# A change to a kernel

A Trainium2 kernel in raw Bass. Each change is traced through the code before it is run; then its result is given, and at the end why.

## The inputs

From the reference program:

~~~python
kernel_name = 'mk_xattn_ffn_d1_seqx_r4_a66b46'
~~~

The reference program's inputs, by name, type and shape:

~~~text
x: float32 [2, 1024, 256]
ctx_1024: float32 [2, 154, 256]
L0_xattn_proj_q: float32 [16, 256, 64]
L0_xattn_bias_q: float32 [1, 16, 1, 64]
L0_xattn_proj_k: float32 [16, 256, 64]
L0_xattn_bias_k: float32 [1, 16, 1, 64]
L0_xattn_proj_v: float32 [16, 256, 64]
L0_xattn_bias_v: float32 [1, 16, 1, 64]
L0_xattn_w_out: float32 [256, 1024]
L0_ffn_w_gate: float32 [704, 256]
L0_ffn_w_up: float32 [704, 256]
L0_ffn_w_down: float32 [256, 704]
~~~

## The kernel

This version passes the check below. Parts that the changes do not touch are left out, as marked.

~~~python
from contextlib import ExitStack
import numpy as np
import concourse.bass as bass
from concourse import mybir
ALU = mybir.AluOpType
ACT = mybir.ActivationFunctionType
AX = mybir.AxisListType
F32 = mybir.dt.float32
F16 = mybir.dt.float16
I32 = mybir.dt.int32
P = 128
B, N, D = 2, 1024, 256
L = 154
H, DK = 16, 64
F = 704
BLOCK = 16
EPS = 1e-5
NEWTON = 3
LN_STEPS = 10 + 3 * NEWTON
KC = D // P
STEPS = N // P
PAIRS = H // 2
PW = 2 * L
QUADS = PAIRS // 2
QW = 2 * PW
SC = H * L
CHUNKS = -(-SC // P)
SCP = CHUNKS * P
GROUPS = CHUNKS // 4
W1 = 2 * F
W1T = W1 // P
GU = F // 2
FC = -(-F // P)
FP_ = FC * P
WALL = W1T * D + KC * F
W_STEPS = 6
WSLICE = WALL // W_STEPS
WS = 16.0
VWS = 1.0 / 16.0
VW_SCALE = WS * WS * VWS
LOGIT = 1.0 / (WS * WS * DK ** 0.5)
FS = 32.0
HS = 16.0
TURN_LAG = 3
DOWN_LAG = 4
MAGIC = 1.5 * 2.0 ** 22
SIXTH = float(np.float32(1) / np.float32(6))
BELOW = 1.0 - 2.0 ** -24
def shift(i, s, d):
    return i + (s + d) // 2, (s + d) % 2
def peeled(i, n):
    return isinstance(i, int) and i == n
def last_tile(i, s):
    return peeled(i, STEPS - 1) and s == 1
def exists(i):
    return not isinstance(i, int) or 0 <= i < STEPS
def wait(eng, sem, value):
    if not isinstance(value, int) or value > 0:
        eng.wait_ge(sem, value)
def step_of(t):
    return t // 2, t % 2
def steps(eng, body, first=1, last=STEPS - 1):
    for i in range(first):
        body(i)
    with eng.Fori(first, last) as i:
        body(i)
    for i in range(last, STEPS):
        body(i)
def xattn_ffn_kernel(nc, x, ctx_in, proj_q, bias_q, proj_k, bias_k, proj_v, bias_v, w_out,
                     w_gate, w_up, w_down, out):
    with ExitStack() as ctx:
        def sb(name, shape, dt):
            return ctx.enter_context(nc.sbuf_tensor(name, shape, dt))
        def sem(name):
            return ctx.enter_context(nc.semaphore(name))
        xs = sb("xs", [P, B, STEPS, D], F32)
        wq_h = sb("wq_h", [P, KC, H * DK], F16)
        wq_l = sb("wq_l", [P, KC, H * DK], F16)
        kbd_h = sb("kbd_h", [P, B, PAIRS, PW], F16)
        kbd_l = sb("kbd_l", [P, B, PAIRS, PW], F16)
        vw = sb("vw", [P, B, CHUNKS, 2 * D], F16)
        wot_h = sb("wot_h", [P, PAIRS, D], F16)
        wot_l = sb("wot_l", [P, PAIRS, D], F16)
        wffn = sb("wffn", [P, WALL], F32)
        ident = sb("ident", [P, P], F32)
        biasT = sb("biasT", [P, 3 * PAIRS], F32)
        stats = sb("stats", [P, B * STEPS, 6], F32)
        ln = sb("ln", [P, 11, B * STEPS], F32)
        MEAN, RSTD, MINUS_MEAN = 8, 9, 10
        xn = sb("xn", [P, B, D], F32)
        xnT_h = sb("xnT_h", [P, KC, B * P], F16)
        xnT_l = sb("xnT_l", [P, KC, B * P], F16)
        negmax = sb("negmax", [P, 2, H], F32)
        ebias = sb("ebias", [P, 2, H], F32)
        rsum = sb("rsum", [P, 2, H], F32)
        rinv = sb("rinv", [P, 2, H], F32)
        minus_magic = sb("minus_magic", [P, 1], F32)
        unused = sb("unused", [P, 2], F32)
        bias_rows = sb("bias_rows", [3 * PAIRS, P], F32)
        RAW = H * KC * DK
        arena = sb("arena", [P, 6 * RAW], F32)
        raw = {n: arena[:, j * RAW:(j + 1) * RAW] for j, n in enumerate("qkvo")}
        arena16 = arena[:, 4 * RAW:6 * RAW].bitcast(F16)
        wk_h, wk_l, wv_h, wv_l = (arena16[:, j * RAW:(j + 1) * RAW].rearrange("p (c n) -> p c n", c=KC)
                                  for j in range(4))
        q_h, q_l = (raw["q"].bitcast(F16)[:, j * RAW:(j + 1) * RAW]
                    .rearrange("p (a t) -> p a t", a=PAIRS) for j in range(2))
        prob = arena[:, RAW:RAW + 2 * SCP].rearrange("p (s n) -> p s n", s=2)
        PT0 = RAW + 2 * SCP
        pT = arena[:, PT0:PT0 + GROUPS * 512].bitcast(F16).rearrange("p (a g n) -> p a g n", a=2, g=GROUPS)
        QT0 = PT0 + GROUPS * 512
        assert QT0 + 2 * WSLICE <= 6 * RAW
        wtmp = [arena[:, QT0 + j * WSLICE:QT0 + (j + 1) * WSLICE] for j in range(2)]
        wtmp.append(sb("wtmp2", [P, WSLICE], F32)[:, :])
        arena2 = sb("arena2", [P, 4 * B * SCP], F16)
        vbd_h, vbd_l = (arena2[:, j * 2 * B * SCP:(j + 1) * 2 * B * SCP]
                        .rearrange("p (r b n) -> p r b n", r=2, b=B) for j in range(2))
        a2 = arena2[:, :].bitcast(F32)
        cursor = [0]
        def take(n):
            cursor[0] += n
            assert cursor[0] <= 2 * B * SCP
            return a2[:, cursor[0] - n:cursor[0]]
        w1_h, w1_l = (take(KC * W1 // 2).bitcast(F16).rearrange("p (c n) -> p c n", c=KC) for _ in range(2))
        wdT = take(FC * D).bitcast(F16).rearrange("p (c n) -> p c n", c=FC)
        hq = take(2 * FP_).rearrange("p (s n) -> p s n", s=2)
        hT_h, hT_l = (take(FP_).bitcast(F16).rearrange("p (s n) -> p s n", s=2) for _ in range(2))
        silu = take(F)
        mark = [RAW]
        def over(n):
            mark[0] += n
            assert mark[0] <= 6 * RAW
            return arena[:, mark[0] - n:mark[0]]
        x_tmp = tuple(over(2 * D) for _ in range(3))
        assert mark[0] <= RAW + SCP
        hid = over(2 * F).rearrange("p (s n) -> p s n", s=2)
        h_tmp = [tuple(over(F) for _ in range(3)) for _ in range(2)]
        y = take(2 * D).rearrange("p (s n) -> p s n", s=2)
        xq = take(2 * D).rearrange("p (s n) -> p s n", s=2)
        xnorm = take(2 * D).rearrange("p (s n) -> p s n", s=2)
        blk_w = sb("blk_w", [P, 3, F // BLOCK], F32)
        blk_h = sb("blk_h", [P, 2, 4, F // BLOCK], F32)
        blk_x = sb("blk_x", [P, 3, 2 * D // BLOCK], F32)
        vw16 = vw[:, B - 1].rearrange("p c n -> p (c n)")
        cT_h, cT_l = (vw16[:, j * KC * B * L:(j + 1) * KC * B * L].rearrange("p (c n) -> p c n", c=KC) for j in range(2))
        ctx_rows = vw16[0:L // 2, 2 * KC * B * L:2 * KC * B * L + 4 * B * D].bitcast(F32).rearrange("p (j d) -> p j d", j=2 * B)
        ps = ctx.enter_context(nc.psum_tensor("ps", [P, 8, 512], F32))
        T_BANK, O_BANK, Q_BANK = 4, 6, 7
        HT_BANK, D_BANK, XT_BANK = 4, 6, 7
        RING = 6
        ld_ctx, ld_k, ld_v, ld_o = sem("ld_ctx"), sem("ld_k"), sem("ld_v"), sem("ld_o")
        ld_x0, ld_x, ld_q, ld_ffn, ld_bias = sem("ld_x0"), sem("ld_x"), sem("ld_q"), sem("ld_ffn"), sem("ld_bias")
        ident_zero, ident_ready = sem("ident_zero"), sem("ident_ready")
        kbd_zero, vbd_zero, pad_zero = sem("kbd_zero"), sem("vbd_zero"), sem("pad_zero")
        bias_ready = sem("bias_ready")
        w_scaled, w_high, w_low = sem("w_scaled"), sem("w_high"), sem("w_low")
        job_mm, job_high, job_low = sem("job_mm"), sem("job_high"), sem("job_low")
        stats_done, ln_step = sem("stats_done"), sem("ln_step")
        xn_ready, xt_mm, xt_high, xt_low = sem("xn_ready"), sem("xt_mm"), sem("xt_high"), sem("xt_low")
        q_mm, q_high, q_low = sem("q_mm"), sem("q_high"), sem("q_low")
        scored, max_done, ebias_ready = sem("scored"), sem("max_done"), sem("ebias_ready")
        exp_done, rinv_ready, normed = sem("exp_done"), sem("rinv_ready"), sem("normed")
        pt_mm, pt_high, pt_low = sem("pt_mm"), sem("pt_high"), sem("pt_low")
        mixed, x1_ready = sem("mixed"), sem("x1_ready")
        wscaled, wvalued, wpower = sem("wscaled"), sem("wvalued"), sem("wpower")
        wmagic, wgrid = sem("wmagic"), sem("wgrid")
        wq_round, wq_done = sem("wq_round"), sem("wq_done")
        wt_mm, wt_high, wt_low, pad2_zero = sem("wt_mm"), sem("wt_high"), sem("wt_low"), sem("pad2_zero")
        xcentred, xnormed, xscaled, xvalued, xpower = sem("xcentred"), sem("xnormed"), sem("xscaled"), sem("xvalued"), sem("xpower")
        xmagic, xgrid, xq_round, xq_done = sem("xmagic"), sem("xgrid"), sem("xq_round"), sem("xq_done")
        xqt_mm, xqt_high, xqt_low = sem("xqt_mm"), sem("xqt_high"), sem("xqt_low")
        gu_mm, silu_done, hid_ready = sem("gu_mm"), sem("silu_done"), sem("hid_ready")
# ... lines 173 to 175 left out
        LAST_STEPS = 6
# ... lines 177 to 179 left out
        J_BIAS = 0
        J_CTX = 1
        J_K = J_CTX + KC
        J_WO = J_K + PAIRS
        J_V = J_WO + PAIRS // 2
        J_VW = J_V + PAIRS
        J_END = J_VW + B * CHUNKS // 2
        WT_JOBS = [("w1", c, j) for c in range(KC) for j in range(0, W1T, 4)] + \
                  [("wd", 0, j) for j in range(0, FC, 2)]
        W1_JOBS = KC * -(-W1T // 4)
        def jobs_of(g):
            return range(W1_JOBS * g // GROUPS, W1_JOBS * (g + 1) // GROUPS)
        def down_jobs(s):
            return (range(W1_JOBS, len(WT_JOBS) - 1), range(len(WT_JOBS) - 1, len(WT_JOBS)))[s]
        def wt_bank(n):
            return n % 4 if n < W1_JOBS else HT_BANK + n % 2
        def ht_bank(i, s):
            from_end = 2 * STEPS - (2 * i + s) if isinstance(i, int) else 0
            return {3: 0, 2: 2}.get(from_end, HT_BANK)
        def ht_banks(i, s):
            n = ht_bank(i, s)
            return ps[:, n:n + 2, :].rearrange("p a n -> p (a n)")[:, 0:FP_]
        J_B1 = J_VW + CHUNKS // 2
        def bank_of(n):
            return n % RING if n < J_B1 else 4 + (n - J_B1) % 4
        def bank(n):
            return ps[:, bank_of(n), :]
        def q_bank(i, j):
            return O_BANK + j % 2 if isinstance(i, int) and i == 0 else Q_BANK
        def pairs_of(c):
            return [p for p in range(PAIRS) if PW * p < P * (c + 1) and PW * (p + 1) > P * c]
        def spread(v):
            return v.unsqueeze(2).to_broadcast([P, v.shape[1], BLOCK])
        def blocks(v):
            return v.rearrange("p (b e) -> p b e", e=BLOCK)
        def both(v):
            return v.rearrange("p s n -> p (s n)")
        def by_chunk(name):
            return raw[name].rearrange("p (h c k) -> p c h k", c=KC, k=DK)
        def heads_of(part, c):
            return part[:, c].rearrange("p (h k) -> p h k", h=H)
        def last_quad(g):
            return min(QUADS - 1, (512 * g + 511) // QW)
# ... lines 223 to 226 left out
        def _(sp):
            sp.dma_start(ctx_rows, ctx_in.rearrange("b (s p) d -> p (b s) d", p=L // 2)).then_inc(ld_ctx, 16)
            for j, bias in enumerate((bias_q, bias_k, bias_v)):
                sp.dma_start(bias_rows[j * PAIRS:(j + 1) * PAIRS, :],
                             bias.rearrange("o (a u) z k -> (o a) (u z k)", u=2)).then_inc(ld_bias, 16)
            def load_proj(name, w, s):
                sp.dma_start(raw[name].rearrange("p (h n) -> p h n", h=H),
                             w.rearrange("h (p c) k -> p h (c k)", c=KC)).then_inc(s, 16)
# ... lines 235 to 249 left out
            def store(i):
                for s in range(B):
                    wait(sp, y_ready, 2 * i + s + 1)
                    sp.dma_start(out[s, bass.ds(i * P, P), :], y[:, s, :]).then_inc(stored[s], 16)
# ... lines 254 to 258 left out
        def _(pe):
            def three(o, a_h, a_l, b_h, b_l, start, stop):
                pe.matmul(o, a_h, b_h, start=start, stop=False)
                pe.matmul(o, a_h, b_l, start=False, stop=False)
                return pe.matmul(o, a_l, b_h, start=False, stop=stop)
            def free(n):
                before = [m for m in range(n) if bank_of(m) == bank_of(n)]
                if before:
                    wait(pe, job_low, before[-1] + 1)
            pe.wait_ge(ident_ready, 1)
            pe.wait_ge(ld_bias, 48)
            pe.transpose(bank(J_BIAS)[:, 0:3 * PAIRS], bias_rows[:, :],
                         ident[0:3 * PAIRS, 0:3 * PAIRS]).then_inc(job_mm, 1)
            pe.wait_ge(ld_ctx, 16)
            rows = ctx_rows.rearrange("p j (d c) -> p j c d", c=KC)
            for c in range(KC):
                for j in range(2 * B):
                    last = pe.transpose(bank(J_CTX + c)[:, j * L // 2:(j + 1) * L // 2], rows[:, j, c],
                                        ident[0:L // 2, 0:L // 2])
                last.then_inc(job_mm, 1)
            pe.wait_ge(job_low, J_CTX + KC)
            pe.wait_ge(w_low, 1)
            for p in range(PAIRS):
                free(J_K + p)
                for c in range(KC):
                    last = three(bank(J_K + p)[:, 0:B * L], wk_h[:, c, p * P:(p + 1) * P],
                                 wk_l[:, c, p * P:(p + 1) * P], cT_h[:, c], cT_l[:, c], c == 0, c == KC - 1)
                last.then_inc(job_mm, 1)
            pe.wait_ge(ld_o, 16)
            wo = raw["o"].rearrange("p (r n) -> p r n", r=KC)
            for j in range(PAIRS // 2):
                free(J_WO + j)
                for k in range(2):
                    for r in range(KC):
                        last = pe.transpose(bank(J_WO + j)[:, (2 * k + r) * P:(2 * k + r + 1) * P],
                                            wo[:, r, (2 * j + k) * P:(2 * j + k + 1) * P], ident[:, :])
                last.then_inc(job_mm, 1)
            def fold(n):
                free(n)
                b, j = divmod(n - J_VW, CHUNKS // 2)
                pe.wait_ge(job_low, J_V + pairs_of(2 * j + 1)[-1] + 1)
                for k in range(2):
                    c = 2 * j + k
                    o = bank(n)[:, k * D:(k + 1) * D]
                    heads = pairs_of(c)
                    for p in heads:
                        last = three(o, vbd_h[:, p % 2, b, c * P:(c + 1) * P], vbd_l[:, p % 2, b, c * P:(c + 1) * P],
                                     wot_h[:, p], wot_l[:, p], p == heads[0], p == heads[-1])
                last.then_inc(job_mm, 1)
            def turn_x(i):
                pe.wait_ge(xn_ready, i + 1)
                wait(pe, q_low, QUADS * i)
                v = xn[:, :, :].rearrange("p s (d c) -> p s c d", c=KC)
                for c in range(KC):
                    for s in range(B):
                        last = pe.transpose(ps[:, Q_BANK, (2 * c + s) * P:(2 * c + s + 1) * P], v[:, s, c], ident[:, :])
                last.then_inc(xt_mm, 1)
            def query(i, j):
                if j == 0:
                    pe.wait_ge(xt_low, i + 1)
                elif q_bank(i, j) == q_bank(i, j - 1):
                    pe.wait_ge(q_low, QUADS * i + j)
                else:
                    wait(pe, q_low, j - 1)
                for k in range(2):
                    p = 2 * j + k
                    for c in range(KC):
                        last = three(ps[:, q_bank(i, j), k * 256:(k + 1) * 256], wq_h[:, c, p * P:(p + 1) * P],
                                     wq_l[:, c, p * P:(p + 1) * P], xnT_h[:, c], xnT_l[:, c], c == 0, c == KC - 1)
                last.then_inc(q_mm, 1)
            def score(i, s, j):
                n = QUADS * (2 * i + s) + j
                if s == 0:
                    pe.wait_ge(q_low, QUADS * i + j + 1)
                wait(pe, exp_done, n - 1)
                for k in range(2):
                    p = 2 * j + k
                    last = three(ps[:, 2 * (j % 2) + k, 0:PW], q_h[:, p, s * P:(s + 1) * P], q_l[:, p, s * P:(s + 1) * P],
                                 kbd_h[:, s, p], kbd_l[:, s, p], True, True)
                last.then_inc(scored, 1)
            def turn_p(i, s, g):
                pe.wait_ge(normed, QUADS * (2 * i + s) + last_quad(g) + 1)
                wait(pe, pt_low, GROUPS * (2 * i + s) + g - 1)
                for k in range(4):
                    last = pe.transpose(ps[:, T_BANK + (s + g) % 2, k * P:(k + 1) * P],
                                        prob[:, s, g * 512 + k * P:g * 512 + (k + 1) * P], ident[:, :])
                last.then_inc(pt_mm, 1)
            def mix(i, s, g):
                if g == 0:
                    wait(pe, x1_ready, 2 * i + s)
                pe.wait_ge(pt_low, GROUPS * (2 * i + s) + g + 1)
                for k in range(4):
                    c = 4 * g + k
                    last = three(ps[:, O_BANK, 0:D], pT[:, 0, g, k * P:(k + 1) * P], pT[:, 1, g, k * P:(k + 1) * P],
                                 vw[:, s, c, 0:D], vw[:, s, c, D:2 * D], c == 0, c == CHUNKS - 1)
                last.then_inc(mixed, 1)
            def turn_weights(jobs):
                for n in jobs:
# ... lines 357 to 361 left out
                    if before: pe.wait_ge(wt_low, before[-1] + 1)
                    o = ps[:, wt_bank(n), :]
                    if kind == "w1":
                        for k in range(min(4, W1T - j0)):
# ... lines 366 to 390 left out
            for p in range(PAIRS):
                free(J_V + p)
                for c in range(KC):
                    last = three(bank(J_V + p)[:, 0:B * L], wv_h[:, c, p * P:(p + 1) * P],
                                 wv_l[:, c, p * P:(p + 1) * P], cT_h[:, c], cT_l[:, c], c == 0, c == KC - 1)
                last.then_inc(job_mm, 1)
            fold(J_VW)
            fold(J_VW + 1)
            pe.wait_ge(w_low, 3)
            for j in range(QUADS):
                query(0, j)
                fold(J_VW + 2 * j + 2)
                fold(J_VW + 2 * j + 3)
            pe.wait_ge(job_low, J_B1)
            score(0, 0, 0)
            score(0, 0, 1)
            pe.wait_ge(q_low, QUADS)
            for n in range(J_B1, J_END):
                fold(n)
                if n == J_B1 + 1: score(0, 0, 2)
                if n == J_B1 + 3: score(0, 0, 3)
            pe.wait_ge(job_low, J_END)
            steps(pe, attention)
            def turn_xq(i, s):
                t = 2 * i + s
                pe.wait_ge(xq_done, i + 1)
                wait(pe, xqt_low, t)
                for c in range(KC):
                    last = pe.transpose(ps[:, XT_BANK, c * P:(c + 1) * P], xq[:, s, c * P:(c + 1) * P], ident[:, :])
                last.then_inc(xqt_mm, 1)
            def gate_up(i, s):
                t = 2 * i + s
                pe.wait_ge(xqt_low, t + 1)
                wait(pe, hid_ready, t)
                for m in range(4):
                    for c in range(KC):
                        last = three(ps[:, m, 0:GU], xnT_h[:, c, s * P:(s + 1) * P], xnT_l[:, c, s * P:(s + 1) * P],
                                     w1_h[:, c, m * GU:(m + 1) * GU], w1_l[:, c, m * GU:(m + 1) * GU],
                                     c == 0, c == KC - 1)
                last.then_inc(gu_mm, 1)
            def turn_h(i, s):
# ... lines 432 to 440 left out
                for c in range(FC):
                    last = pe.transpose(ps[:, ht_bank(i, s) + c // 4, (c % 4) * P:(c % 4 + 1) * P],
                                        hq[:, s, c * P:(c + 1) * P], ident[:, :])
                last.then_inc(ht_mm, 1)
            def down(i, s):
                t = 2 * i + s
                pe.wait_ge(ht_low, t + 1)
                wait(pe, y_copied, t)
                for c in range(FC):
                    last = three(ps[:, D_BANK, 0:D], hT_h[:, s, c * P:(c + 1) * P], hT_l[:, s, c * P:(c + 1) * P],
                                 wdT[:, c, 0:D], wdT[:, c, D:2 * D], c == 0, c == FC - 1)
                last.then_inc(down_mm, 1)
            def ffn(i):
                for s in range(B):
                    turned, summed = shift(i, s, -TURN_LAG), shift(i, s, -DOWN_LAG)
                    gate_up(i, s)
                    if not (peeled(i, 0) and s == 0) and exists(shift(i, s, 1)[0]): turn_xq(*shift(i, s, 1))
                    if peeled(i, 0): turn_weights(down_jobs(s))
                    if peeled(i, 2) and s == 0: pe.wait_ge(wt_low, len(WT_JOBS))
                    if exists(summed[0]): down(*summed)
                    if exists(turned[0]): turn_h(*turned)
# ... lines 462 to 468 left out
            turn_h(*step_of(last - 2))
            down(*step_of(last - 3))
            turn_h(*step_of(last - 1))
            down(*step_of(last - 2))
            turn_h(*step_of(last))
            down(*step_of(last - 1))
            down(*step_of(last))
        @block.scalar
        def _(act):
            def split_proj(name, high, scale):
                for c in range(KC):
                    act.activation(heads_of(high, c), by_chunk(name)[:, c], ACT.Copy, scale=scale).then_inc(w_high, 1)
            for c in range(KC):
                act.wait_ge(job_mm, J_CTX + c + 1)
                act.activation(cT_h[:, c], bank(J_CTX + c)[:, 0:B * L], ACT.Copy).then_inc(job_high, 1)
            act.wait_ge(ld_k, 16)
            split_proj("k", wk_h, WS)
            act.wait_ge(bias_ready, 1)
            act.wait_ge(kbd_zero, 1)
            def heads_out(n, dst_h, col, bcol):
                act.wait_ge(job_mm, n + 1)
                for u in range(2):
                    r = slice(u * DK, (u + 1) * DK)
                    last = act.activation(dst_h[r, :, col + u * L:col + (u + 1) * L],
                                          bank(n)[r, 0:B * L].rearrange("p (b n) -> p b n", b=B),
                                          ACT.Identity, bias=biasT[r, bcol:bcol + 1])
                last.then_inc(job_high, 1)
            for p in range(PAIRS):
                heads_out(J_K + p, kbd_h[:, :, p, :], 0, PAIRS + p)
                if p == 2:
                    act.wait_ge(w_scaled, 1)
                    split_proj("v", wv_h, 1.0)
            for j in range(PAIRS // 2):
                act.wait_ge(job_mm, J_WO + j + 1)
                act.activation(wot_h[:, 2 * j:2 * j + 2].rearrange("p a d -> p (a d)"), bank(J_WO + j),
                               ACT.Copy, scale=WS).then_inc(job_high, 1)
            def x_high(i):
                act.wait_ge(xt_mm, i + 1)
                act.activation(xnT_h[:, :, :].rearrange("p c t -> p (c t)"), ps[:, Q_BANK, :], ACT.Copy).then_inc(xt_high, 1)
            x_high(0)
            act.wait_ge(vbd_zero, 1)
            for p in range(PAIRS):
                heads_out(J_V + p, vbd_h[:, p % 2], PW * p, 2 * PAIRS + p)
                if p == 2:
                    act.wait_ge(w_scaled, 2)
                    split_proj("q", wq_h, 1.0)
            def vw_high(n):
                b, j = divmod(n - J_VW, CHUNKS // 2)
                act.wait_ge(job_mm, n + 1)
                act.activation(vw[:, b, 2 * j:2 * j + 2, 0:D], bank(n).rearrange("p (k d) -> p k d", k=2), ACT.Copy,
                               scale=VWS).then_inc(job_high, 1)
            def q_high_part(i, j):
                act.wait_ge(q_mm, QUADS * i + j + 1)
                for k in range(2):
                    last = act.activation(q_h[:, 2 * j + k], ps[:, q_bank(i, j), k * 256:(k + 1) * 256], ACT.Identity,
                                          bias=biasT[:, 2 * j + k:2 * j + k + 1])
                last.then_inc(q_high, 1)
            def exps(i, s, j):
                act.wait_ge(ebias_ready, QUADS * (2 * i + s) + j + 1)
                for k in range(4):
                    h = 4 * j + k
                    last = act.activation(prob[:, s, h * L:(h + 1) * L],
                                          ps[:, 2 * (j % 2) + k // 2, (k % 2) * L:(k % 2 + 1) * L],
                                          ACT.Exp, bias=ebias[:, s, h:h + 1], scale=LOGIT,
                                          accum_out=rsum[:, s, h:h + 1])
                last.then_inc(exp_done, 1)
            def p_high(i, s, g):
                t = 2 * i + s
                act.wait_ge(pt_mm, GROUPS * t + g + 1)
                wait(act, mixed, GROUPS * (t - 1) + g + 1)
                act.activation(pT[:, 0, g, :], ps[:, T_BANK + (s + g) % 2, :], ACT.Copy).then_inc(pt_high, 1)
            def weights_high(jobs):
                for n in jobs:
                    kind, c, j0 = WT_JOBS[n]
                    act.wait_ge(wt_mm, n + 1)
                    o = ps[:, wt_bank(n), :]
                    if kind == "w1":
                        w = min(4, W1T - j0) * P
                        last = act.activation(w1_h[:, c, j0 * P:j0 * P + w], o[:, 0:w], ACT.Copy, scale=FS)
                    else:
                        for k in range(2):
# ... lines 550 to 552 left out
            def magic_h(i, s):
                t = 2 * i + s
                _, e, m = h_tmp[s]
                act.wait_ge(hpower, t + 1)
                act.activation(m, e, ACT.Relu, scale=MAGIC, bias=minus_magic[:, 0:1]).then_inc(hmagic, 1)
                act.wait_ge(hmagic, 2 * t + 1)
                act.activation(m, m, ACT.Copy, bias=MAGIC).then_inc(hmagic, 1)
            def normal_x(i):
                wait(act, xvalued, i)
                for s in range(B):
                    last = act.activation(xnorm[:, s], xs[:, s, bass.ds(i, 1), :].rearrange("p o d -> p (o d)"),
                                          ACT.Identity, bias=ln[:, MINUS_MEAN, bass.ds(s * STEPS + i, 1)])
                last.then_inc(xcentred, 1)
                act.wait_ge(xcentred, i + 1)
                for s in range(B):
                    last = act.activation(xnorm[:, s], xnorm[:, s], ACT.Copy,
                                          scale=ln[:, RSTD, bass.ds(s * STEPS + i, 1)])
                last.then_inc(xnormed, 1)
            def xq_high(i, s):
                act.wait_ge(xqt_mm, 2 * i + s + 1)
                act.activation(xnT_h[:, :, s * P:(s + 1) * P], ps[:, XT_BANK, 0:D].rearrange("p (c t) -> p c t", c=KC),
                               ACT.Copy).then_inc(xqt_high, 1)
            def attention(i):
# ... lines 576 to 595 left out
            act.activation(unused[:, 0:1], biasT[:, 0:1], ACT.Exp)
            act.wait_ge(pad_zero, 1)
            exps(0, 0, 0)
            for k in range(CHUNKS // 2):
# ... lines 600 to 602 left out
            def silu_gate(i, s):
                act.wait_ge(gu_mm, 2 * i + s + 1)
                act.activation(silu.rearrange("p (m n) -> p m n", m=2), ps[:, 0:2, 0:GU], ACT.Silu,
                               scale=1.0 / FS).then_inc(silu_done, 1)
            def h_high(i, s):
                act.wait_ge(ht_mm, 2 * i + s + 1)
                act.activation(hT_h[:, s], ht_banks(i, s),
                               ACT.Copy, scale=HS).then_inc(ht_high, 1)
            def y_copy(i, s):
                act.wait_ge(down_mm, 2 * i + s + 1)
                wait(act, stored[s], 16 * i)
                act.activation(y[:, s], ps[:, D_BANK, 0:D], ACT.Copy, scale=1.0 / (HS * FS)).then_inc(y_copied, 1)
            def ffn(i):
                for s in range(B):
                    turned, summed = shift(i, s, -TURN_LAG), shift(i, s, -DOWN_LAG)
                    silu_gate(i, s)
                    if not (peeled(i, 0) and s == 0) and exists(shift(i, s, 1)[0]): xq_high(*shift(i, s, 1))
                    if peeled(i, 0): weights_high(down_jobs(s))
                    if exists(shift(i, s, -1)[0]): magic_h(*shift(i, s, -1))
                    if exists(turned[0]): h_high(*turned)
                    if exists(summed[0]): y_copy(*summed)
                    if peeled(i, 2) and s == 1: act.wait_ge(ln_step, 4 * LN_STEPS)
                    if s == 0 and exists(i + 2): normal_x(i + 2)
# ... lines 626 to 642 left out
        def _(dve):
            dve.wait_ge(job_mm, J_BIAS + 1)
            dve.tensor_scalar(biasT[:, :], bank(J_BIAS)[:, 0:3 * PAIRS], WS, None, ALU.mult).then_inc(bias_ready, 1)
            dve.wait_ge(bias_ready, 1)
            dve.tensor_scalar(ln[:, 7, 0:1], biasT[:, 0:1], 1.0, None, ALU.mult).then_inc(job_low, 1)
            for c in range(KC):
                dve.wait_ge(job_high, c + 1)
                dve.tensor_tensor(cT_l[:, c], bank(J_CTX + c)[:, 0:B * L], cT_h[:, c], ALU.subtract).then_inc(job_low, 1)
            dve.wait_ge(ld_k, 16)
            for c in range(KC):
# ... lines 653 to 656 left out
            def row_stats(b, i):
                return dve.bn_stats(stats[:, bass.ds(b * STEPS + i, 1), :].rearrange("p o k -> p (o k)"),
                                    xs[:, b, bass.ds(i, 1), :].rearrange("p o d -> p (o d)"))
            def layernorm(t0, t1, base, parts=range(2 + NEWTON)):
                st = stats[:, :, :].rearrange("p (b t) k -> p k b t", b=B)[:, :, :, t0:t1]
                r = [ln[:, j].rearrange("p (b t) -> p b t", b=B)[:, :, t0:t1] for j in range(11)]
                step = [base + (0 if parts[0] == 0 else 8 if parts[0] == 1 else 10 + 3 * (parts[0] - 2))]
                def done(ins, last=True):
                    ins.then_inc(ln_step, 1)
                    step[0] += 1
                    if last:
                        dve.wait_ge(ln_step, step[0])
                if 0 in parts:
                    done(dve.tensor_tensor(r[0], st[:, 1], st[:, 4], ALU.add), False)
                    done(dve.tensor_tensor(r[1], st[:, 1], st[:, 4], ALU.subtract), False)
                    done(dve.tensor_tensor(r[2], st[:, 2], st[:, 5], ALU.add))
                    done(dve.tensor_scalar(r[MEAN], r[0], 0.5, None, ALU.mult), False)
                    done(dve.tensor_scalar(r[MINUS_MEAN], r[0], -0.5, None, ALU.mult), False)
                    done(dve.scalar_tensor_tensor(r[3], r[1], 0.25, r[1], ALU.mult, ALU.mult), False)
                    done(dve.tensor_scalar(r[4], r[2], 1.0 / D, EPS, ALU.mult, ALU.add))
                    done(dve.tensor_tensor(r[5], r[4], r[3], ALU.add))
                if 1 in parts:
                    done(dve.tensor_scalar(r[6].bitcast(I32), r[5].bitcast(I32), 1, None, ALU.logical_shift_right))
                    done(dve.tensor_scalar(r[RSTD].bitcast(I32), r[6].bitcast(I32), -1.0, float(0x5F375A00), ALU.mult, ALU.add))
                for k in range(NEWTON):
                    if 2 + k in parts:
                        done(dve.scalar_tensor_tensor(r[6], r[RSTD], -0.5, r[RSTD], ALU.mult, ALU.mult))
                        done(dve.tensor_tensor(r[7], r[6], r[5], ALU.mult))
                        done(dve.scalar_tensor_tensor(r[RSTD], r[7], 1.5, r[RSTD], ALU.add, ALU.mult))
                assert step[0] <= base + LN_STEPS
            def vw_low(n):
                c = 2 * ((n - J_VW) % (CHUNKS // 2))
                b = (n - J_VW) // (CHUNKS // 2)
                dve.wait_ge(job_high, n)
                dve.scalar_tensor_tensor(vw[:, b, c:c + 2, D:2 * D], bank(n).rearrange("p (k d) -> p k d", k=2), VWS,
                                         vw[:, b, c:c + 2, 0:D], ALU.mult, ALU.subtract).then_inc(job_low, 1)
            def normalise_x(i):
                for s in range(B):
                    last = dve.tensor_scalar(xn[:, s], xs[:, s, bass.ds(i, 1), :].rearrange("p o d -> p (o d)"),
                                             ln[:, MEAN, bass.ds(s * STEPS + i, 1)], ln[:, RSTD, bass.ds(s * STEPS + i, 1)],
                                             ALU.subtract, ALU.mult)
                last.then_inc(xn_ready, 1)
            dve.wait_ge(ld_x0, 16 * B)
            for b in range(B):
                row_stats(b, 0).then_inc(stats_done, 1)
            dve.wait_ge(stats_done, B)
            layernorm(0, 1, 0)
            normalise_x(0)
            def heads_out(n, dst_h, dst_l, col, bcol):
                dve.wait_ge(job_high, n)
                for u in range(2):
                    r = slice(u * DK, (u + 1) * DK)
                    cols = slice(col + u * L, col + (u + 1) * L)
                    last = dve.scalar_tensor_tensor(dst_l[r, :, cols],
                                                    bank(n)[r, 0:B * L].rearrange("p (b n) -> p b n", b=B),
                                                    biasT[r, bcol:bcol + 1], dst_h[r, :, cols], ALU.add, ALU.subtract)
                last.then_inc(job_low, 1)
            dve.wait_ge(kbd_zero, 2)
            def scale_proj(name, ld):
                dve.wait_ge(ld, 16)
                dve.tensor_scalar(raw[name], raw[name], WS, None, ALU.mult).then_inc(w_scaled, 1)
            for p in range(PAIRS):
                heads_out(J_K + p, kbd_h[:, :, p, :], kbd_l[:, :, p, :], 0, PAIRS + p)
                if p == 1: scale_proj("v", ld_v)
            for j in range(PAIRS // 2):
                dve.wait_ge(job_high, J_WO + j)
                dve.scalar_tensor_tensor(wot_l[:, 2 * j:2 * j + 2].rearrange("p a d -> p (a d)"), bank(J_WO + j), WS,
                                         wot_h[:, 2 * j:2 * j + 2].rearrange("p a d -> p (a d)"),
                                         ALU.mult, ALU.subtract).then_inc(job_low, 1)
            def q_low_part(i, j):
                dve.wait_ge(q_high, QUADS * i + j + 1)
                for k in range(2):
                    last = dve.scalar_tensor_tensor(q_l[:, 2 * j + k], ps[:, q_bank(i, j), k * 256:(k + 1) * 256],
                                                    biasT[:, 2 * j + k:2 * j + k + 1], q_h[:, 2 * j + k],
                                                    ALU.add, ALU.subtract)
                last.then_inc(q_low, 1)
            def row_max(i, s, j):
                n = QUADS * (2 * i + s) + j + 1
                dve.wait_ge(scored, n)
                v = ps[:, 2 * (j % 2):2 * (j % 2) + 2, 0:PW].rearrange("p a (u n) -> p a u n", u=2)
                dve.tensor_reduce(negmax[:, s, 4 * j:4 * j + 4].rearrange("p (a u) -> p a u", a=2), v, AX.X, ALU.max,
                                  negate=True).then_inc(max_done, 1)
                dve.wait_ge(max_done, n)
                dve.tensor_scalar(ebias[:, s, 4 * j:4 * j + 4], negmax[:, s, 4 * j:4 * j + 4], LOGIT, None,
                                  ALU.mult).then_inc(ebias_ready, 1)
            def inverse(i, s, j):
                dve.wait_ge(exp_done, QUADS * (2 * i + s) + j + 1)
                dve.reciprocal(rinv[:, s, 4 * j:4 * j + 4], rsum[:, s, 4 * j:4 * j + 4]).then_inc(rinv_ready, 1)
            def p_low(i, s, g):
                dve.wait_ge(pt_high, GROUPS * (2 * i + s) + g + 1)
                dve.tensor_tensor(pT[:, 1, g, :], ps[:, T_BANK + (s + g) % 2, :], pT[:, 0, g, :],
                                  ALU.subtract).then_inc(pt_low, 1)
            def add_attention(i, s):
                t = 2 * i + s + 1
                xv = xs[:, s, bass.ds(i, 1), :].rearrange("p o d -> p (o d)")
                dve.wait_ge(mixed, GROUPS * t)
                dve.scalar_tensor_tensor(xv, ps[:, O_BANK, 0:D], 1.0 / VW_SCALE, xv, ALU.mult, ALU.add).then_inc(x1_ready, 1)
                dve.wait_ge(x1_ready, t)
                row_stats(s, i).then_inc(stats_done, 1)
            def block_scales(src, r, done, t):
                amax, scale, inv = r
                dve.tensor_reduce(amax, blocks(src), AX.X, ALU.max, apply_absolute_value=True).then_inc(done, 1)
                dve.wait_ge(done, 3 * t + 1)
                dve.tensor_scalar(scale, amax, SIXTH, 1e-12, ALU.mult, ALU.max).then_inc(done, 1)
                dve.wait_ge(done, 3 * t + 2)
                dve.reciprocal(inv, scale).then_inc(done, 1)
            def power(tmp, valued, done, t):
                v, e, _ = tmp
                dve.wait_ge(valued, t + 1)
                dve.tensor_scalar(e.bitcast(I32), v.bitcast(I32), 0x7F800000, None, ALU.bitwise_and).then_inc(done, 1)
            def grid(tmp, done):
                v, e, m = tmp
                dve.scalar_tensor_tensor(e, v, BELOW, m, ALU.mult, ALU.add).then_inc(done, 1)
            def to_grid(tmp, valued, powered, magic_done, done, t):
                power(tmp, valued, powered, t)
                dve.wait_ge(powered, t + 1)
                dve.tensor_scalar(tmp[2], tmp[1], 1.0, MAGIC, ALU.max, ALU.mult).then_inc(magic_done, 1)
                dve.wait_ge(magic_done, t + 1)
                grid(tmp, done)
            def weights_to_grid(i):
                dve.wait_ge(wscaled, 3 * i + 3)
                dve.tensor_tensor(blocks(wtmp[0]), blocks(wffn[:, bass.ds(i * WSLICE, WSLICE)]), spread(blk_w[:, 2]),
                                  ALU.mult).then_inc(wvalued, 1)
                to_grid(wtmp, wvalued, wpower, wmagic, wgrid, i)
# ... lines 781 to 795 left out
            def scales_x(i):
                wait(dve, xq_done, i)
                dve.wait_ge(xnormed, i + 1)
                block_scales(both(xnorm), [blk_x[:, r] for r in range(3)], xscaled, i)
            def grid_x(i):
                to_grid(x_tmp, xvalued, xpower, xmagic, xgrid, i)
            def xq_low(i, s):
                dve.wait_ge(xqt_high, 2 * i + s + 1)
                dve.tensor_tensor(xnT_l[:, :, s * P:(s + 1) * P], ps[:, XT_BANK, 0:D].rearrange("p (c t) -> p c t", c=KC),
                                  xnT_h[:, :, s * P:(s + 1) * P], ALU.subtract).then_inc(xqt_low, 1)
            def attention(i):
                n = i + 1
# ... lines 808 to 829 left out
            def x_low(i):
                dve.wait_ge(xt_high, i + 1)
                dve.tensor_tensor(xnT_l[:, :, :].rearrange("p c t -> p (c t)"), ps[:, Q_BANK, :],
                                  xnT_h[:, :, :].rearrange("p c t -> p (c t)"), ALU.subtract).then_inc(xt_low, 1)
            x_low(0)
            dve.wait_ge(vbd_zero, 2)
            for p in range(PAIRS):
                heads_out(J_V + p, vbd_h[:, p % 2], vbd_l[:, p % 2], PW * p, 2 * PAIRS + p)
                if p == 0: scale_proj("q", ld_q)
            def stats_of(i):
                for b in range(B):
                    row_stats(b, i).then_inc(stats_done, 1)
# ... lines 842 to 867 left out
            def hidden(i, s):
                t = 2 * i + s
                dve.wait_ge(silu_done, t + 1)
                dve.scalar_tensor_tensor(hid[:, s].rearrange("p (m n) -> p m n", m=2), ps[:, 2:4, 0:GU], 1.0 / FS,
                                         silu.rearrange("p (m n) -> p m n", m=2), ALU.mult, ALU.mult).then_inc(hid_ready, 1)
            def scales_h(i, s):
                t = 2 * i + s
                dve.wait_ge(hid_ready, t + 1)
                block_scales(hid[:, s], [blk_h[:, s, r] for r in range(3)], hscaled, t)
            def power_h(i, s):
                t = 2 * i + s
                wait(dve, hq_done, t - 1)
                dve.tensor_scalar(blk_h[:, s, 3], blk_h[:, s, 1], 1.0, None, ALU.mult)
                power(h_tmp[s], hvalued, hpower, t)
            def grid_h(i, s):
                dve.wait_ge(hmagic, 2 * (2 * i + s) + 2)
                grid(h_tmp[s], hgrid)
            def quantise_last(i, s):
                v, e, m = h_tmp[s]
                t = 2 * i + s
                def then(ins, n):
                    ins.then_inc(hq_last, 1)
                    dve.wait_ge(hq_last, n)
# ... lines 891 to 893 left out
                then(dve.tensor_scalar(e.bitcast(I32), v.bitcast(I32), 0x7F800000, None, ALU.bitwise_and), 2)
                then(dve.tensor_scalar(m, e, 1.0, MAGIC, ALU.max, ALU.mult), 3)
                then(dve.scalar_tensor_tensor(e, v, BELOW, m, ALU.mult, ALU.add), 4)
                dve.wait_ge(ht_mm, t - 1)
                then(dve.tensor_tensor(e, e, m, ALU.subtract), 5)
                then(dve.tensor_tensor(blocks(hq[:, s, 0:F]), blocks(e), spread(blk_h[:, s, 1]), ALU.mult), LAST_STEPS)
            def h_low(i, s):
                dve.wait_ge(ht_high, 2 * i + s + 1)
                dve.scalar_tensor_tensor(hT_l[:, s], ht_banks(i, s), HS, hT_h[:, s], ALU.mult, ALU.subtract).then_inc(ht_low, 1)
            def ffn(i):
                for s in range(B):
# ... lines 905 to 915 left out
                    if last_tile(i, s):
                        h_low(*shift(i, s, -2))
                    elif exists(shift(i, s, -TURN_LAG)[0]):
                        h_low(*shift(i, s, -TURN_LAG))
                    if last_tile(i, s):
                        quantise_last(i, s)
                    else:
                        power_h(i, s)
            steps(dve, ffn, first=2, last=STEPS - 2)
            for t in range(2 * STEPS - 2, 2 * STEPS):
                h_low(*step_of(t))
        @block.gpsimd
        def _(pool):
            pool.memset(minus_magic[:, :], -MAGIC)
            pool.memset(ident[:, :], 0.0).then_inc(ident_zero, 1)
            pool.wait_ge(ident_zero, 1)
            pool.affine_select(out=ident[:, :], in_=ident[:, :], compare_op=ALU.not_equal, fill=1.0, base=0,
                               pattern=[[-1, P]], channel_multiplier=1).then_inc(ident_ready, 1)
            for t in (kbd_h, kbd_l):
                pool.memset(t[:, :, :, :].rearrange("p b a n -> p (b a n)").bitcast(F32), 0.0).then_inc(kbd_zero, 1)
            for j in range(2):
                pool.memset(arena2[:, j * 2 * B * SCP:(j + 1) * 2 * B * SCP].bitcast(F32), 0.0).then_inc(vbd_zero, 1)
            for n, name, high, low in ((1, "v", wv_h, wv_l), (2, "q", wq_h, wq_l)):
                pool.wait_ge(w_scaled, n)
                for c in range(KC):
                    pool.wait_ge(w_high, KC * n + c + 1)
                    last = pool.tensor_tensor(heads_of(low, c), by_chunk(name)[:, c], heads_of(high, c), ALU.subtract)
                last.then_inc(w_low, 1)
            pool.wait_ge(job_mm, J_VW)
            pool.memset(prob[:, :, SC:SCP], 0.0).then_inc(pad_zero, 1)
            def norm(i, s, j):
                pool.wait_ge(rinv_ready, QUADS * (2 * i + s) + j + 1)
                v = prob[:, s, j * QW:(j + 1) * QW].rearrange("p (h n) -> p h n", h=4)
                pool.tensor_tensor(v, v, rinv[:, s, 4 * j:4 * j + 4].unsqueeze(2).to_broadcast([P, 4, L]),
                                   ALU.mult).then_inc(normed, 1)
            def value(v, src, inv, scaled, valued, t):
                pool.wait_ge(scaled, 3 * t + 3)
                pool.tensor_tensor(blocks(v), blocks(src), spread(inv), ALU.mult).then_inc(valued, 1)
            def round_off(dst, e, m, scale, rounded, done, t):
                pool.tensor_tensor(e, e, m, ALU.subtract).then_inc(rounded, 1)
                pool.wait_ge(rounded, t + 1)
                pool.tensor_tensor(blocks(dst), blocks(e), spread(scale), ALU.mult).then_inc(done, 1)
            def value_x(i):
                value(x_tmp[0], both(xnorm), blk_x[:, 2], xscaled, xvalued, i)
            def round_x(i):
                wait(pool, xqt_mm, 2 * i)
                pool.wait_ge(xgrid, i + 1)
                round_off(both(xq), x_tmp[1], x_tmp[2], blk_x[:, 1], xq_round, xq_done, i)
            for j in range(QUADS):
                norm(0, 0, j)
            def attention(i):
                for s in range(B):
                    ni, ns = shift(i, s, 1)
                    for j in range(QUADS):
                        if exists(ni): norm(ni, ns, j)
                    if s == 1 and not (isinstance(i, int) and i >= W_STEPS):
                        pool.wait_ge(wgrid, i + 1)
                        round_off(wffn[:, bass.ds(i * WSLICE, WSLICE)], wtmp[1], wtmp[2], blk_w[:, 1],
                                  wq_round, wq_done, i)
            pool.wait_ge(job_mm, J_END)
            pool.memset(wdT[:, FC - 1, :].bitcast(F32), 0.0)
            pool.memset(hq[:, :, F:FP_], 0.0).then_inc(pad2_zero, 1)
# ... lines 978 to 981 left out
            def value_h(i, s):
                value(h_tmp[s][0], hid[:, s], blk_h[:, s, 2], hscaled, hvalued, 2 * i + s)
            def round_h(i, s):
                t = 2 * i + s
                wait(pool, ht_mm, t - 1)
                pool.wait_ge(hgrid, t + 1)
                round_off(hq[:, s, 0:F], h_tmp[s][1], h_tmp[s][2], blk_h[:, s, 3], hq_round, hq_done, t)
            def add_x1(i, s):
                pool.wait_ge(y_copied, 2 * i + s + 1)
                pool.tensor_tensor(y[:, s], y[:, s], xs[:, s, bass.ds(i, 1), :].rearrange("p o d -> p (o d)"),
                                   ALU.add).then_inc(y_ready, 1)
            def ffn(i):
                for s in range(B):
                    if s == 0 and exists(i + 1): round_x(i + 1)
                    if not last_tile(i, s): value_h(i, s)
                    if s == 1 and exists(i + 2): value_x(i + 2)
                    if exists(shift(i, s, -1)[0]): round_h(*shift(i, s, -1))
                    if exists(shift(i, s, -DOWN_LAG)[0]): add_x1(*shift(i, s, -DOWN_LAG))
# ... lines 1000 to 1002 left out
_INS = ['x', 'ctx_1024', 'L0_xattn_proj_q', 'L0_xattn_bias_q', 'L0_xattn_proj_k', 'L0_xattn_bias_k',
        'L0_xattn_proj_v', 'L0_xattn_bias_v', 'L0_xattn_w_out', 'L0_ffn_w_gate', 'L0_ffn_w_up', 'L0_ffn_w_down']
def kernel(**inputs):
# ... lines 1006 to 1011 left out
    for name in _INS:
        a = _np.ascontiguousarray(inputs[name])
        arrays[f"in_{name}_dram"] = a
        args.append(nc.dram_tensor(f"in_{name}_dram", a.shape, _mybir.dt.from_np(a.dtype), kind="ExternalInput").ap())
    args.append(nc.dram_tensor("out_dram", (B, N, D), _mybir.dt.float32, kind="ExternalOutput").ap())
# ... lines 1017 to 1020 left out
~~~

## The check

Each version is built for the chip and then run in the instruction-level simulator with its race detector on. The run must end, and the outputs must be finite and agree with the reference within bounds. A version can fail by a data race, a semaphore race, a deadlock, NaN or inf, wrong values, a read of memory that it has not written, or a refusal by the build. The simulator fills memory that was never written with NaN and refuses most reads of bytes that still belong to an earlier tile. The race detector takes semaphore waits and drains, with what follows from them, as order. Queue order serves between TensorE's matmuls and transposes, except in the row-tile case below; on another engine it does not order a compute instruction's write after an earlier compute instruction's read, whatever the distance. It also counts as data races, when nothing orders them, two engines on one PSUM bank and 32-partition quadrant, reads included; two matmuls from different row tiles of one tiling mode into one bank and quadrant; and two Pool instructions in which different Q7 cores both read or both write the same 16 partitions, the cores being counted from each operand's start partition. A wait on an engine's compute instruction covers its earlier compute instructions. Most reads of SBUF or PSUM bytes last written under another tensor's name are refused, padding included.

## Change 1, to the kernel above

~~~diff
--- before.py
+++ after.py
@@ -333,8 +333,11 @@
                 wait(pe, exp_done, n - 1)
                 for k in range(2):
                     p = 2 * j + k
-                    last = three(ps[:, 2 * (j % 2) + k, 0:PW], q_h[:, p, s * P:(s + 1) * P], q_l[:, p, s * P:(s + 1) * P],
-                                 kbd_h[:, s, p], kbd_l[:, s, p], True, True)
+                    for n, (q, kt) in enumerate(((q_h, kbd_h), (q_h, kbd_l), (q_l, kbd_h))):
+                        for u in range(2):
+                            r, cols = slice(u * DK, (u + 1) * DK), slice(u * L, (u + 1) * L)
+                            last = pe.matmul(ps[:, 2 * (j % 2) + k, cols], q[r, p, s * P:(s + 1) * P], kt[r, s, p, cols],
+                                             start=n == 0, stop=n == 2)
                 last.then_inc(scored, 1)
             def turn_p(i, s, g):
                 pe.wait_ge(normed, QUADS * (2 * i + s) + last_quad(g) + 1)
~~~

### Trace

1. The diff has one hunk, inside `score(i, s, j)`. The two `three(...)` calls with K = 128 become, per k, six `pe.matmul` calls: three operand pairs (n = 0, 1, 2) times two halves u. Touched: PSUM banks `2 * (j % 2) + k` (0 to 3), columns 0:154 and 154:308, and partition halves 0:64 and 64:128 of `q_h`, `q_l`, `kbd_h`, `kbd_l`. The name `n` is rebound. `last.then_inc(scored, 1)` stays.

2. Does rebinding `n` spoil a wait? `n = QUADS * (2 * i + s) + j` is used in `wait(pe, exp_done, n - 1)`, which precedes the loop. Nothing after the loop in `score` reads the old value. This closes at `wait(pe, exp_done, n - 1)`.

3. Shapes, with p = 0, s = 0, u = 1: `q[64:128, 0, 0:128]` is [64, 128], and `kt[64:128, 0, 0, 154:308]` is [64, 154]. The output is [128, 154], starting at byte 616 of the bank and ending at byte 1232, below 2048. Both operands are F16 in SBUF and start on the same partition, 64. The output is F32 in PSUM. The operands are legal.

4. Are the halves the right data? The key blocks come from `dst_h[r, :, col + u * L:col + (u + 1) * L]` with `r = slice(u * DK, (u + 1) * DK)`, so head u of the pair sits on rows 64u..64u+63 and columns 154u..154u+153. The rest of the block was zero from `kbd_zero`. Leaving out the zero products keeps the mathematics, and `q_h[:, 2 * j + k]` and `q_l` are written on all 128 partitions before `pe.wait_ge(q_low, QUADS * i + j + 1)`. Initialisation and content close here.

5. Order between matmuls, first trip `score(0, 0, 0)`, k = 0, bank 0. The first call is n = 0, u = 0: rows 0:64, row tile 0, output partitions 0:128, columns 0:154. The next is n = 0, u = 1: rows 64:128, row tile 64, output partitions 0:128, columns 154:308. Both are 64-row by 128-column tiles, hence one tiling mode. Both write bank 0 in all four quadrants. Does anything stand between them? No `wait_ge` and no `then_inc` lie inside the loops; the only increment is on `last` after k = 1. The Trainium skill (PSUM page) states that two TensorE writes from different row tiles of one mode into one bank and quadrant raise the collision error, and disjoint columns do not help, since the rule goes by bank and quadrant. The check exempts exactly this case from TensorE queue order. The suspicion stands: the pair is unordered.

6. The same repeats on every later trip: n = 1, u = 0 follows n = 0, u = 1, again across row tiles in bank 0. For k = 1 it is bank 1. A middle trip such as i = 3, s = 1, j = 2 uses banks 0 and 1, j = 3 uses banks 2 and 3, and i = 7, s = 1, j = 3 again uses 2 and 3. No schedule avoids it.

7. Accumulation flags, bank 0, even if the matmuls ran strictly in turn. At n = 0, u = 0, `start=n == 0` is true: bits of the bank clear, then columns 0:154 are set. At n = 0, u = 1, start is true again: the Trainium skill (PSUM page) says this clears the whole 2 KiB bank on the written quadrants, so columns 0:154 lose their bits while their data stays. At n = 1, u = 0, start is false and the bits are clear, so `q_h * kbd_l` overwrites the `q_h * kbd_h` product. At n = 2, `q_l * kbd_h` adds to that. Columns 0:154 end with only the two correction terms.

8. Columns 154:308 keep their bits and get all three terms. So the even head of every pair has near-zero scores and an almost flat softmax. The numbers are finite, but attention for eight of sixteen heads is wrong. That is a second certain fault.

9. Cross-engine traffic: `row_max` waits on `scored`, which sits on the last matmul (k = 1, n = 2, u = 1), and reuse of a bank pair still follows `exp_done` of two quads earlier. These consumer waits keep their counts, one increment per quad.

10. Weighing: two certain faults. The unordered writes from row tiles 0 and 64 into bank 0 occur at the first two matmuls of `score(0, 0, 0)`, and the race detector meets them before any output exists to compare. The forecast is a data race, with wrong values as the runner-up.

Verdict before the run: it fails with a data race (chance of passing: 2 in 100).

### Result

The version failed with a data race.

~~~text
PsumBankConflict: PSUM bank conflict (core 0): PE WRITE(ps) and the earlier PE WRITE(ps) both use PSUM bank 0, partitions 0-31, and nothing orders them: the earlier instruction is PE instruction #255 and engine PE is only synchronized with PE instructions through #254. PSUM collision: two Tensor Engine matmuls from different row tiles (stationary operands at SBUF partitions 0 and 64, tiling mode 64x128) write the same PSUM bank quadrant (partitions 0-127 and 0-127) without ordering. The PE array runs different row tiles of one tiling mode concurrently; on trn2 this is NRT error 1004 (PSUM_COLLISION) at 4 or more fp32 columns per matmul and silently wrong sums at 1-2 columns.
Prior Instruction I-405 :  PE Matmult wait:S[q_low]>=1 out=[dt.float32@ps_set:[[4096, 128], [1, 154]]] in=[dt.float16@kbd_h_set:[[4928, 64], [1, 154]], dt.float16@arena_set:[[24576, 64], [1, 128]]] start_tensor_calc=True stop_tensor_calc=False tile_size=(64, 128) tile_position=(0, 0) 
Current Instruction I-406 :  PE Matmult out=[dt.float32@ps_set+154:[[4096, 128], [1, 154]]] in=[dt.float16@kbd_h_set+315546:[[4928, 64], [1, 154]], dt.float16@arena_set+1572864:[[24576, 64], [1, 128]]] start_tensor_calc=True stop_tensor_calc=False tile_size=(64, 128) tile_position=(64, 0) 
~~~

## Trying a fix

Step 5 found it: I-405 (rows 0:64, `kbd_h`) and I-406 (rows 64:128, column 154) share bank 0. Giving each half its own bank separates the row tiles; it also closes step 7, since each bank then completes k = 0 before k = 1 starts.

~~~diff
--- before.py
+++ after.py
@@ -337,5 +337,5 @@
                         for u in range(2):
                             r, cols = slice(u * DK, (u + 1) * DK), slice(u * L, (u + 1) * L)
-                            last = pe.matmul(ps[:, 2 * (j % 2) + k, cols], q[r, p, s * P:(s + 1) * P], kt[r, s, p, cols],
+                            last = pe.matmul(ps[:, 2 * (j % 2) + u, k * L:(k + 1) * L], q[r, p, s * P:(s + 1) * P], kt[r, s, p, cols],
                                              start=n == 0, stop=n == 2)
                 last.then_inc(scored, 1)
@@ -532,5 +532,5 @@
                     h = 4 * j + k
                     last = act.activation(prob[:, s, h * L:(h + 1) * L],
-                                          ps[:, 2 * (j % 2) + k // 2, (k % 2) * L:(k % 2 + 1) * L],
+                                          ps[:, 2 * (j % 2) + k % 2, (k // 2) * L:(k // 2 + 1) * L],
                                           ACT.Exp, bias=ebias[:, s, h:h + 1], scale=LOGIT,
                                           accum_out=rsum[:, s, h:h + 1])
@@ -737,5 +737,5 @@
                 n = QUADS * (2 * i + s) + j + 1
                 dve.wait_ge(scored, n)
-                v = ps[:, 2 * (j % 2):2 * (j % 2) + 2, 0:PW].rearrange("p a (u n) -> p a u n", u=2)
+                v = ps[:, 2 * (j % 2):2 * (j % 2) + 2, 0:PW].rearrange("p u (a n) -> p a u n", a=2)
                 dve.tensor_reduce(negmax[:, s, 4 * j:4 * j + 4].rearrange("p (a u) -> p a u", a=2), v, AX.X, ALU.max,
                                   negate=True).then_inc(max_done, 1)
~~~

Row tile 0 writes only banks 0 and 2, row tile 64 only 1 and 3, on every trip. A bank's k = 1 start clears bits of a finished k = 0 sum, not its data. The quad's bank pair, `scored` and `exp_done` counts stay. The new risk is head order: `row_max` and `exps` both read head 4j + 2k + u from bank u, column block k. A permuted PSUM view in the reduction is a small build risk. Chance of passing: 92 in 100.

The patched version passed the check.

The run confirms that the patched version passes, its halves in separate banks and both readers following; it was not run on a chip. The patch cures the fault: no wait is added, the half-height products stay, and neither an overlap nor a part of the change is given up. No other printed place needs mending.

## Why change 1 failed

The PSUM page of the Trainium skill gives the deciding rule: matmuls from different row tiles of one tiling mode run concurrently and may not write one bank and quadrant unordered, disjoint columns or not. The old `three(...)` calls used all 128 rows in one tile, so queue order sufficed. A chip would be harmed too: each matmul writes 154 columns, and the page measured error 1004 at 4 or more.

The trace in hindsight. The forecast before the first run was right, and step 5 decided it, naming the very pair that the message reports.

Step 7's second fault, the `start` of u = 1 clearing the bits of u = 0, was not run by itself, but follows from the PSUM page. The patched version lacks it: within each bank the k = 0 group finishes its three matmuls before the k = 1 group starts, so the later clear costs no partial sum.

To carry over. When one full-height matmul is split into row halves, check that matmuls from different row tiles of one tiling mode never write the same PSUM bank and quadrant unordered. Also check that no `start` falls between the matmuls of another group open in that bank and quadrant.
